# A change to a kernel

A Trainium2 kernel in raw Bass. Each change is traced through the code before it is run; then its result is given, and at the end why.

## The inputs

The reference program's inputs, by name, type and shape:

~~~text
x: float32 [6250, 256]
src: int32 [100000]
dst: int32 [100000]
edge_weight1: float32 [100000, 1]
L0_gnn_mW1: float32 [513, 256]
L0_gnn_mb1: float32 [256]
L0_gnn_ln_g: float32 [256]
L0_gnn_ln_b: float32 [256]
L0_gnn_mW2: float32 [256, 256]
L0_gnn_mb2: float32 [256]
L0_gnn_uW1: float32 [512, 256]
L0_gnn_ub1: float32 [256]
L0_gnn_uW2: float32 [256, 256]
L0_gnn_ub2: float32 [256]
L0_ffn_router_w: float32 [8, 256]
L0_ffn_w1: float32 [8, 256, 256]
L0_ffn_b1: float32 [8, 256]
L0_ffn_w2: float32 [8, 256, 256]
L0_ffn_b2: float32 [8, 256]
~~~

## The kernel

This version passes the check below. Parts that the changes do not touch are left out, as marked.

~~~python
from contextlib import ExitStack
import numpy as np
import concourse.bass as bass
from concourse import mybir
from concourse.alu_op_type import AluOpType as ALU
f32, bf16, i32 = mybir.dt.float32, mybir.dt.bfloat16, mybir.dt.int32
i16 = mybir.dt.int16
ACT = mybir.ActivationFunctionType
AX = mybir.AxisListType
P = 128
N, D, E, X = 6250, 256, 100000, 8
KC = D // P
NB = 125
BK = N // NB
EC = E // NB
CQ = 4
CF = 2 * CQ
GC = 50
NG = EC // GC
SB = 10
NS = GC // SB
# ... lines 22 to 26 left out
G = ((E + NG * BK * (CQ - 1)) // CQ + BK * (CT - 1)) // CT
PAIRS = -(-G // 2)
TB = 4
# ... lines 30 to 43 left out
assert BK * NB == N and EC * NB == E and NG * GC == EC and NS * SB == GC
# ... lines 45 to 47 left out
CB = 2
NC = GC // CB
# ... lines 50 to 77 left out
    last = (n - 1) // unroll
# ... lines 79 to 93 left out
def wait(eng, sem, value):
    if isinstance(value, int) and value <= 0:
        return
    eng.wait_ge(sem, value)
# ... lines 98 to 101 left out
def gnn_moe_kernel(nc, x, src, dst, edge_w, mW1, mb1, ln_g, ln_b, mW2, mb2, uW1, ub1, uW2, ub2,
                   router_w, w1, b1, w2, b2, out):
    ctx = ExitStack()
    with ctx:
        def sb(name, shape, dt=f32):
            return ctx.enter_context(nc.sbuf_tensor(name, shape, dt))
        def sem(name):
            return ctx.enter_context(nc.semaphore(name))
        ctx.enter_context(nc.allow_non_contiguous_dma(reason="small vectors laid along partitions"))
        recd = nc.dram_tensor("edge_records", (CH + NG * SPARE, CF), f32).ap()
# ... lines 112 to 134 left out
        ps = ctx.enter_context(nc.psum_tensor("ps", [P, 8, 512], f32))
        at = [0]
        def cut(floats, shape=None, dt=f32, restart=False, **dims):
# ... lines 138 to 151 left out
        def chunks(dt=f32):
            return cut(NG * BX, "p (g b) -> p g b", dt=dt, g=NG)
        nchi = chunks(i32)
        at[0] = 0
        nch, lc, before, delta, step_of, lcp, fresh = [chunks() for _ in range(7)]
        sel = [chunks() for _ in range(2)]
        ring_end = RI * SB * (P + 2 * LO)
        nchi = cut(NG * BX, "p (g b) -> p g b", dt=i32, g=NG)
        dsum = cut(NG * KQ, "p (g k) -> p g k", g=NG)
        jj = cut(NG * KQ, "p (g k) -> p g k", g=NG)
# ... lines 162 to 164 left out
        hi1 = cut(RI * SB * P, "p (r c n) -> p r c n", r=RI, c=SB)
        lov = cut(RI * SB * 2 * LO, "p (r c n f) -> p r c n f", r=RI, c=SB, n=LO)
        assert at[0] == ring_end
        lo1 = cut(2 * SB * LO // 2, "p (r c n) -> p r c n", dt=bf16, r=2, c=SB)
        prod = cut(2 * GC // NS * BK, "p (r c b) -> p r c b", r=2, c=SB)
        val = cut(EC * 2, "p (c f) -> p c f", f=2)
        onesf = cut(P)
        onesh = cut(P // 2, dt=bf16)
        trib = cut(P // 2, dt=bf16)
        pick = cut(NC, dt=bf16)[:, 0:2 * NC - 1]
        ahead = cut(NC + 1, dt=bf16)[:, 0:NC]
        spare = cut(NG)
# ... lines 177 to 201 left out
        tt = cut(NG * BK // 2, "p (g b) -> p g b", dt=bf16, g=NG)
        home = cut(NG * KQ, "p (g k) -> p g k", dt=i32, g=NG)
        ohb = ablk[:, :, :, :].rearrange("p b k n -> p (b k n)")
        ohl = rec[:, :, :].rearrange("p g f -> p (g f)").bitcast(bf16)
        def one_hot(g):
            flat = ohb[:, g * GC * BK:(g + 1) * GC * BK] if g < NG - 1 else ohl[:, 0:GC * BK]
            return flat.rearrange("p (c b) -> p c b", c=GC)
        prods = prod.rearrange("p r c b -> p (r c b)")
# ... lines 210 to 224 left out
        passed_pool = sem("passed_pool")
        passed_dve = sem("passed_dve")
        passed_act = sem("passed_act")
        src_in = sem("src_in")
        edges_in = sem("edges_in")
        x_in = sem("x_in")
        w_in = sem("w_in")
        w2_in = sem("w2_in")
        consts = sem("consts")
        zeros_set = sem("zeros_set")
        zeros_out = sem("zeros_out")
        pads_set = sem("pads_set")
        rk = sem("vector_chain")
        tri_ready = sem("tri_ready")
        oh_ready = sem("block_one_hots")
        cnt_ps = sem("counts_summed")
        tt_ps = sem("column_counts")
        tt_ready = sem("column_counts_copied")
        lc_ready = sem("chunk_starts")
        blk_ready = sem("blk_ready")
        blk_out = sem("blk_out")
        blk_in = sem("blk_in")
# ... lines 247 to 252 stand in the diff
        stat_mean = sem("row_means")
        stat_sq = sem("row_spreads")
        scat = [sem(f"scattered{i}") for i in range(RG)]
        scat_done = sem("scat_done")
        recl_in = sem("records_in")
        rows_ready = sem("rows_ready")
        rows_out = sem("rows_out")
        cols_ready = sem("columns_ready")
        cols_tr = sem("columns_turned")
        rel_copied = sem("rel_copied")
        dst_copied = sem("dst_copied")
        var_ready = sem("var_ready")
        std_ready = sem("std_ready")
        wcol_ready = sem("wcol_ready")
        wcol_out = sem("wcol_out")
        wcol_in = sem("wcol_in")
        w2g_ready = sem("w2g_ready")
        w2m_ready = sem("w2m_ready")
        bias_set = sem("bias_set")
        bias_ready = sem("bias_parts")
        hn_coef = sem("hn_coefficients")
        hn_ready = sem("hn_ready")
        hn_tr = sem("hn_tr")
        hnT_ready = sem("hnT_ready")
        ab_ready = sem("ab_ready")
# ... lines 278 to 283 left out
        u_ps = sem("u_ps")
        u_copied = sem("u_copied")
        u_stored = [sem("u_stored0"), sem("u_stored1")]
        LATE = BK - NG * NS // 2
        MID = BK - 2
        uouts = [uout, prods[:, 0:KC * 2 * NB].rearrange("p (k u n) -> p k u n", k=KC, u=2)]
        def late(t):
            return t >= BK - LATE
# ... lines 292 to 301 left out
        with nc.Block() as block:
            @block.sync
            def _(sp):
# ... lines 305 to 343 left out
                for t in range(BK - LATE):
                    stores(t)
                sp.wait_ge(sorted_ps, EC // SB)
                sp.dma_start(W2raw.rearrange("p (k n) -> p k n", k=KC),
                             mW2.rearrange("(k p) n -> p k n", p=P)).then_inc(w2_in, 16)
                for t in range(BK - LATE, MID):
# ... lines 350 to 370 left out
            def _(pool):
# ... lines 372 to 376 left out
                nc.gpsimd.memset(onesh, 1.0).then_inc(consts, 1)
                nc.gpsimd.memset(pick, 0.0).then_inc(consts, 1)
                nc.gpsimd.memset(ahead, 0.0).then_inc(consts, 1)
                nc.gpsimd.memset(tt[0:65], 0.0).then_inc(consts, 1)
# ... lines 381 to 384 left out
                nc.gpsimd.iota(jj, pattern=[[0, NG], [P, KQ]], base=0, channel_multiplier=1,
                               allow_small_or_imprecise_dtypes=True).then_inc(consts, 1)
                nc.gpsimd.iota(spare, pattern=[[SPARE, NG]], base=CH, channel_multiplier=0,
# ... lines 388 to 395 left out
                def after(ins):
                    made[0] += 1
                    ins.then_inc(bias_set, 1)
                    pool.wait_ge(bias_set, made[0])
                pool.wait_ge(w_in, 16 * 8)
                o, h = slice(0, 1), slice(0, 65)
                after(nc.gpsimd.tensor_copy(wcp[o, 0], w1c[o]))
                after(nc.gpsimd.tensor_tensor(w1c[o], w1c[o], wcp[o, 0], ALU.subtract))
                after(nc.gpsimd.tensor_copy(wcp[o, 1], w1c[o]))
                after(nc.gpsimd.tensor_tensor(w1c[o], w1c[o], wcp[o, 1], ALU.subtract))
                nc.gpsimd.tensor_copy(wcp[o, 2], w1c[o]).then_inc(wcol_ready, 1)
                after(nc.gpsimd.memset(mbp[h], 0.0))
                for k in range(3):
                    row = slice(32 * k, 32 * k + 1)
                    after(nc.gpsimd.tensor_copy(part[h], mb1b[h]))
                    nc.gpsimd.tensor_copy(mbp[row], part[row]).then_inc(bias_ready, 1)
                    pool.wait_ge(bias_ready, k + 1)
                    if k < 2:
                        after(nc.gpsimd.tensor_tensor(mb1b[h], mb1b[h], part[h], ALU.subtract))
                pool.wait_ge(home_ready, 1)
                pool.wait_ge(zeros_out, 64)
                for g in range(NG):
# ... lines 418 to 423 stand in the diff
                for i in range(RG):
                    pool.wait_ge(scat[i], 16 * KQ * (NG // RG))
                for p in TPARTS:
                    nc.gpsimd.dma_start(recl[p], recd[0:CH, :].rearrange("(t r) f -> t (r f)", t=TP)[p]).then_inc(recl_in, 16)
                pool.sem_inc(scat_done, 1)
                nc.gpsimd.memset(tabrow[:, 0:PADT], 0).then_inc(pads_set, 1)
                nc.gpsimd.memset(tabdve[:, 0:PADD], 0).then_inc(pads_set, 1)
            @block.vector
            def _(dve):
                done = [0]
                def link(ins):
                    done[0] += 1
                    ins.then_inc(rk, 1)
                    dve.wait_ge(rk, done[0])
                v = nc.vector
                def block_one_hots(g):
                    cols = blkf[e, g * GC:(g + 1) * GC]
                    v.tensor_tensor(one_hot(g)[e], cols.unsqueeze(2).to_broadcast([NB, GC, BK]),
                                    iota_f[e, 0:BK].unsqueeze(1).to_broadcast([NB, GC, BK]),
                                    ALU.is_equal).then_inc(oh_ready, 1)
                dve.wait_ge(src_in, 16)
                link(v.tensor_copy(srcf[e], srci[e]))
                link(v.tensor_scalar(blkf[e], srcf[e], -float(NB // 2), 1.0 / NB, ALU.add, ALU.mult))
# ... lines 447 to 449 left out
                for g in range(NG - 1):
                    block_one_hots(g)
                dve.wait_ge(zeros_out, 64)
                block_one_hots(NG - 1)
                v.tensor_copy(ahead[0:NC, :], tri[0:NC, 0:NC]).then_inc(tri_ready, 1)
                v.tensor_copy(trib, tri).then_inc(tri_ready, 1)
                for p in (32, 64):
                    v.memset(ahead[p:p + 1, :], float(CQ)).then_inc(tri_ready, 1)
                dve.wait_ge(edges_in, 32)
                link(v.scalar_tensor_tensor(out=relf[e], in0=blkf[e], scalar=-float(NB), in1=srcf[e],
                                            op0=ALU.mult, op1=ALU.add))
                link(v.tensor_scalar(relf[e], relf[e], 1.0, float(1 << 13), ALU.add, ALU.mult))
# ... lines 462 to 466 left out
                link(v.tensor_scalar(nchi[:, :, 0:BK].rearrange("p (h g) b -> p h g b", h=2),
                                     ps[:, 0:2, 0:NG // 2 * BK].rearrange("p h (g b) -> p h g b", g=NG // 2),
# ... lines 469 to 473 left out
                link(v.tensor_tensor_scan(lc.rearrange("p g b -> p (g b)"), fresh.rearrange("p g b -> p (g b)"),
                                          nch.rearrange("p g b -> p (g b)"), 0.0, ALU.mult, ALU.add))
# ... lines 476 to 480 left out
                v.tensor_copy(tt[32:33], step_of[32:33, :, 0:BK]).then_inc(lc_ready, 1)
                v.tensor_tensor(tt[64:65], lc[64:65, :, 0:BK], step_of[64:65, :, 0:BK], ALU.subtract).then_inc(lc_ready, 1)
                dve.wait_ge(lc_ready, 2)
                link(v.memset(before[:, 0, :], 0.0))
                for g in range(1, NG):
                    link(v.tensor_tensor(before[:, g, :], before[:, g - 1, :], nch[:, g - 1, :], ALU.add))
                link(v.tensor_tensor(tot, before[:, NG - 1, 0:BK], nch[:, NG - 1, 0:BK], ALU.add))
                link(v.tensor_scalar(ntilei, tot, float(CT - 1), None, ALU.add))
                link(v.tensor_scalar(ntilei, ntilei, 5, None, ALU.arith_shift_right))
                link(v.tensor_copy(ntile, ntilei))
                link(v.tensor_tensor_scan(start, onesf[:, 0:BK], ntile, 0.0, ALU.mult, ALU.add))
                link(v.tensor_tensor(start, start, ntile, ALU.subtract))
                ge = cmp.rearrange("p (k b) -> p k b", k=TABP)
                link(v.tensor_tensor(ge, start.unsqueeze(1).to_broadcast([P, TABP, BK]),
                                     gidx.unsqueeze(2).to_broadcast([P, TABP, BK]), ALU.is_le))
                link(v.tensor_reduce(out=tblk, in_=ge, axis=AX.X, op=ALU.add))
                v.tensor_scalar(tblki[:, 0], tblk, -1.0, float(3 * D), ALU.add, ALU.mult).then_inc(blk_ready, 1)
                v.tensor_scalar(tblki[:, 1], tblk, -1.0, float(D), ALU.add, ALU.mult).then_inc(blk_ready, 1)
                link(v.tensor_tensor(delta, before, lc, ALU.subtract))
                link(v.tensor_scalar(start, start, float(CT), None, ALU.mult))
                link(v.tensor_tensor(delta[:, :, 0:BK], delta[:, :, 0:BK], start.unsqueeze(1).to_broadcast([P, NG, BK]), ALU.add))
                link(v.tensor_copy(delta[:, :, BK], spare))
                link(v.tensor_copy(step_of[:, :, 0], delta[:, :, 0]))
                link(v.tensor_tensor(step_of[:, :, 1:BX], delta[:, :, 1:BX], delta[:, :, 0:BK], ALU.subtract))
                link(v.tensor_scalar(lcp, lc, pidn[:, 0:1], None, ALU.subtract))
                for k in range(KQ):
                    link(v.scalar_tensor_tensor(out=sel[k % 2], in0=lcp, scalar=float(P * k), in1=step_of,
                                                op0=ALU.is_le, op1=ALU.mult))
                    link(v.tensor_reduce(out=dsum[:, :, k], in_=sel[k % 2], axis=AX.X, op=ALU.add))
                link(v.tensor_tensor(home, dsum, jj, ALU.add))
                dve.sem_inc(home_ready, 1)
# ... lines 512 to 527 stand in the diff
                    link(v.tensor_scalar(ti[e], qi[e], 9, 2, ALU.arith_shift_right, ALU.logical_shift_left))
                    link(v.tensor_scalar(loi[e], qi[e], CQ - 1, None, ALU.bitwise_and))
                def split_b():
                    link(v.tensor_copy(hif[e], hii[e]))
                    link(v.tensor_tensor(lof[e], loi[e], ti[e], ALU.add))
                def operands(g, s):
                    m = g * NS + s
                    r = m % RI
                    wait(dve, sorted_ps, m - RI + 1)
                    wait(dve, lov_ready, m - 1)
                    cols = slice(s * SB, (s + 1) * SB)
                    v.tensor_tensor(lo1[e, m % 2], lof[e, cols].unsqueeze(2).to_broadcast([NB, SB, LO]),
                                    iota_f[e, 0:LO].unsqueeze(1).to_broadcast([NB, SB, LO]), ALU.is_equal).then_inc(rk, 1)
                    done[0] += 1
                    one = done[0]
                    v.tensor_tensor(hi1[e, r], hif[e, cols].unsqueeze(2).to_broadcast([NB, SB, P]),
                                    iota_f[e, :].unsqueeze(1).to_broadcast([NB, SB, P]), ALU.is_equal).then_inc(rk, 1)
                    done[0] += 1
                    dve.wait_ge(rk, one)
                    v.tensor_tensor(lov[e, r], lo1[e, m % 2].unsqueeze(3).to_broadcast([NB, SB, LO, 2]),
                                    val[e, g * GC + s * SB:g * GC + (s + 1) * SB, :].unsqueeze(2).to_broadcast([NB, SB, LO, 2]),
                                    ALU.mult).then_inc(lov_ready, 1)
                def second(t):
                    dve.wait_ge(b_copied, 2 * (t + 1))
                    wait(dve, c3_ready, t)
                    v.tensor_tensor(atmp[e], ps[e, ab_bank(t), 0:D], ablk[e, t, 0], ALU.subtract).then_inc(a_taken, 1)
                def third(t):
                    dve.wait_ge(c2_ready, t + 1)
                    v.tensor_tensor(ablk[e, t, 2], atmp[e], ablk[e, t, 1], ALU.subtract).then_inc(c3_ready, 1)
                def node_parts(m):
                    if m % 2 == 1 and m >= 3:
                        second((m - 3) // 2)
                    if m % 2 == 0 and m >= 4:
                        third((m - 4) // 2)
                dve.wait_ge(bias_ready, 3)
                dve.wait_ge(stat_sq, BK)
# ... lines 564 to 590 stand in the diff
                dve.wait_ge(w2_in, 16)
                for k in range(KC):
                    v.tensor_scalar(W2g[:, k], W2raw[:, k * D:(k + 1) * D], lng[:, k:k + 1], None,
                                    ALU.mult).then_inc(w2g_ready, 1)
                    v.tensor_scalar(lnbb[:, k], onesf, lnb[:, k:k + 1], None, ALU.mult).then_inc(w2g_ready, 1)
                dve.wait_ge(w2m_ready, 1)
                for k in range(KC):
                    v.scalar_tensor_tensor(out=W2c[:, k], in0=ps[:, 0, 0:D], scalar=-1.0 / D, in1=W2g[:, k],
                                           op0=ALU.mult, op1=ALU.add)
                link(v.tensor_tensor(b2c[:, :], b2c[:, :], ps[:, 1, 0:D], ALU.add))
                for t in range(BK - 5, MID):
                    third(t - 1)
                    second(t)
                dve.wait_ge(recl_in, 32)
                pairs = recl.rearrange("p (n f) -> p n f", f=2)
                link(v.tensor_copy(packi, pairs[:, :, 0]))
                link(v.tensor_scalar(relt.bitcast(i32), packi, 13, None, ALU.arith_shift_right))
                link(v.tensor_scalar(packi, packi, (1 << 13) - 1, None, ALU.bitwise_and))
                link(v.tensor_copy(dstt, packi))
                link(v.tensor_scalar(relt, relt.bitcast(i32), -1.0, None, ALU.add))
                dve.sem_inc(cols_ready, 1)
                v.tensor_copy(rowf[:, 0], relt).then_inc(rows_ready, 1)
                link(v.tensor_copy(rowf[:, 1], pairs[:, :, 1]))
# ... lines 614 to 628 left out
            def _(act):
                for h in range(2):
                    act.wait_ge(tt_ps, NG // 2 * (h + 1))
                    nc.scalar.activation(tt[0:NC, NG // 2 * h:NG // 2 * (h + 1), :],
                                         ps[0:NC, 6 + h, 0:NG // 2 * BK].rearrange("p (g b) -> p g b", b=BK),
# ... lines 634 to 645 left out
                def turned(t):
                    act.wait_ge(hn_tr, t + 1)
                    nc.scalar.activation(agg[:, t, 0:KC * NB], ps[:, u_bank(t), 0:KC * NB], ACT.Copy).then_inc(hnT_ready, 1)
                def update_half(t):
                    act.wait_ge(u_ps, t + 1)
# ... lines 651 to 654 left out
                def halves(t):
                    act.wait_ge(ab_ready, t + 1)
                    act.wait_ge(rank_taken, NS * (min((3 * D * (t + 1) - 1) // (GC * BK), NG - 2) + 1))
# ... lines 658 to 677 left out
                for m in range(NG * NS):
                    if m % NS == NS - 1:
                        g = m // NS
# ... lines 681 to 687 left out
                            second(t - 1)
                    else:
                        normal(t + 1)
                        update_half(t)
                        halves(t)
                normal(BK - LATE + 1)
                turned(BK - LATE)
                for t in range(BK - LATE, BK):
                    if t == MID:
                        act.wait_ge(cols_tr, 1)
                        for h in range(2):
                            nc.scalar.activation(rec[:, :, 0].rearrange("p (t k) -> p k t", k=TR)[:, 4 * h:4 * h + 4, :],
                                                 ps[:, h, 0:4 * TP].rearrange("p (k t) -> p k t", k=4),
                                                 ACT.Copy).then_inc(rel_copied, 1)
                    if t + 1 < BK:
                        turned(t + 1)
                    second(t - 1)
                    if t + 2 < BK:
                        normal(t + 2)
                    update_half(t)
                    halves(t)
                second(BK - 1)
# ... lines 710 to 732 stand in the diff
                    h, at_g = g // (NG // 2), g % (NG // 2) * BK
                    for c in range(GC):
                        w = NC - 1 - c // CB
                        last = t_.matmul(ps[0:NC, 6 + h, at_g:at_g + BK], pick[e, w:w + NC], one_hot(g)[e, c, :],
                                         start=(c == 0), stop=(c == GC - 1))
                    last.then_inc(tt_ps, 1)
                for h in range(2):
                    pe.wait_ge(tt_ready, h + 1)
                    t_.matmul(ps[:, h, 0:NG // 2 * BK], onesh[0:NC, :],
                              tt[0:NC, NG // 2 * h:NG // 2 * (h + 1), :].rearrange("p g b -> p (g b)"),
                              start=True, stop=True).then_inc(cnt_ps, 1)
                def turn(t):
                    pe.wait_ge(hn_ready, t + 1)
                    if not late(t - 1):
                        wait(pe, u_copied, t)
                    elif late(t - 2):
                        pe.wait_ge(u_copied, t - 1)
                    else:
                        pe.wait_ge(staged, NG)
                    for k in range(KC):
                        last = t_.transpose(ps[:, u_bank(t), k * NB:(k + 1) * NB], agg[e, t, k * P:(k + 1) * P], ident[e, e])
                    last.then_inc(hn_tr, 1)
                def products(t):
                    hT = agg[:, t, 0:KC * NB].rearrange("p (k n) -> p k n", k=KC)
                    pe.wait_ge(hnT_ready, t + 1)
                    for f in range(KC):
                        for k in range(KC):
                            last = t_.matmul(ps[:, u_bank(t), D + f * NB:D + (f + 1) * NB], uW1h[:, k, f * P:(f + 1) * P], hT[:, k, :],
                                             start=(k == 0), stop=(k == KC - 1))
                    last.then_inc(u_ps, 1)
                    last = t - late(t - 1)
                    wait(pe, a_taken, last)
                    wait(pe, b_copied, 2 * last)
                    for k in range(KC):
                        t_.matmul(ps[e, ab_bank(t), :], hT[:, k, :], W1ab[:, k, :], start=(k == 0), stop=False)
# ... lines 768 to 780 stand in the diff
                        pe.wait_ge(lov_ready, m + 1)
                        r = m % RI
                        for c in range(SB):
                            last = t_.matmul(ps[:, 5, 0:2 * LO], hi1[e, r, c, :],
                                             lov[e, r, c].rearrange("p n f -> p (n f)"),
                                             start=(s + c == 0), stop=(s * SB + c == GC - 1))
                        last.then_inc(sorted_ps, 1)
                        if m % 2 == 0:
# ... lines 789 to 794 stand in the diff
                    products(t)
                pe.wait_ge(w2g_ready, 2 * KC)
                for k in range(KC):
                    nc.tensor.matmul(ps[:, 0, 0:D], onesf, W2g[:, k], start=(k == 0), stop=(k == KC - 1))
                for k in range(KC):
                    last = nc.tensor.matmul(ps[:, 1, 0:D], lnbb[:, k], W2raw[:, k * D:(k + 1) * D],
                                            start=(k == 0), stop=(k == KC - 1))
                last.then_inc(w2m_ready, 1)
                for t in range(BK - 5, MID):
                    turn(t + 1)
                    products(t)
                pe.wait_ge(cols_ready, 1)
                for q, cols in enumerate((relt, dstt)):
                    for k in range(TR):
                        last = t_.transpose(ps[:, 2 * q + k // 4, k % 4 * TP:(k % 4 + 1) * TP], cols[:, k * P:(k + 1) * P],
                                            ident[0:TP, 0:TP])
                    last.then_inc(cols_tr, 1)
                for t in range(MID, BK):
                    if t + 1 < BK:
                        turn(t + 1)
                    products(t)
                pe.wait_ge(dst_copied, 2)
        RE, RB, RS, RT, RO, RQ = 4, 8, 8, 4, 2, 8
# ... lines 818 to 836 left out
        def messages():
            n_pairs, n_tails = PAIRS, TAILS
            own = []
            def sem(name):
                own.append(nc.alloc_semaphore(name=name))
                return own[-1]
# ... lines 843 to 857 left out
            with nc.Block() as block:
                @block.sync
                def _(sp):
                    def step(m):
                        r = m.mod(RO)
                        wait(sp, pe_steps, m.of(TB, TB - RO * TB))
                        cols = bass.ds(m.of(2 * TB * P), 2 * TB * P)
                        sp.dma_start(ohT[0:NB, r], srcd[0, cols].partition_broadcast(NB)).then_inc(rows_in[r], 16)
                        sp.dma_start(ohT[NB:P, r], wtd[:, cols]).then_inc(rows_in[r], 16)
                    pipeline(sp, n_tails, 0, RO, step, peel=2)
                @block.gpsimd
                def _(pool):
                    def gather(m):
# ... lines 871 to 874 left out
                        for u in range(2):
                            c = (r * 2 + u)
                            pool.indirect_dma_start(bg[:, r, u, :], None, dstd,
                                                    bass.IndirectOffsetOnAxis(ap=stage_i[:, c:c + 1], axis=0)).then_inc(gath[r], 16)
# ... lines 879 to 883 left out
                def _(dve):
# ... lines 885 to 897 left out
                    def norm(b, k, last):
# ... lines 899 to 906 left out
                        if k == 0:
                            ins = v.scalar_tensor_tensor(out=tmp, in0=ssum[:, now], scalar=1.0 / D ** 2, in1=ssum[:, now],
                                                         op0=ALU.mult, op1=ALU.mult)
                        elif k == 1:
                            ins = v.scalar_tensor_tensor(out=var, in0=ssq[:, now], scalar=1.0 / D, in1=tmp,
                                                         op0=ALU.mult, op1=ALU.subtract)
# ... lines 913 to 916 left out
                        elif k == 4:
                            ins = v.tensor_scalar(y.bitcast(i32), seed, -1.0, MAGIC, ALU.mult, ALU.add)
                        elif k == 5:
                            ins = v.tensor_scalar(hvar, var, -0.5, None, ALU.mult)
                        elif t == 0:
                            ins = v.tensor_tensor(tmp, y, y, ALU.mult)
                        elif t == 1:
                            ins = v.tensor_tensor(tmp, tmp, hvar, ALU.mult)
                        else:
                            ins = v.scalar_tensor_tensor(out=y, in0=tmp, scalar=1.5, in1=y, op0=ALU.add, op1=ALU.mult)
# ... lines 927 to 941 left out
                    def step(m):
# ... lines 943 to 961 left out
                        if z.within(n_pairs):
# ... lines 963 to 965 left out
                            for u in range(2):
                                last = v.scalar_tensor_tensor(out=zb[:, u], in0=ps[:, 5 + s, u * D:(u + 1) * D],
                                                              scalar=rstd[:, z.mod(RQ), u:u + 1], in1=b2c[:, :],
                                                              op0=ALU.mult, op1=ALU.add)
# ... lines 970 to 976 left out
                        if z.within(n_pairs):
                            v.tensor_tensor(eh[:, z.mod(RE)], iota_n[:, :].unsqueeze(1).to_broadcast([P, 2, NB]),
                                            rec[:, bass.ds(z.of(2), 2), 0:1].to_broadcast([P, 2, NB]),
# ... lines 980 to 1015 left out
                def _(pe):
                    t_ = nc.tensor
                    regs = [t_.alloc_register(f"block_of_tile{j}") for j in range(16)]
                    offs = [None] * 16
                    ablkf = ablk[:, :, :, :].rearrange("p b k n -> p (b k n)")
                    def enter(it):
                        if isinstance(it, int) and 8 * it >= n_pairs:
                            return
                        t_.load(regs, tabrow[0:1, bass.ds(it * 16 + PADT, 16)])
                        offs[:] = [t_.snap(r, min_val=0, max_val=(BK - 1) * 3 * D) for r in regs]
                    def step(m):
                        if m.within(n_pairs):
# ... lines 1028 to 1031 left out
                            for u in range(2):
                                o = offs[2 * m.mod(8) + u]
                                c = (2 * m.mod(TB) + u) * P
                                for k in range(3):
                                    last = t_.matmul(ps[:, 1 + s, u * D:(u + 1) * D], ohT[:, m.mod(8) // TB, c:c + P],
                                                     ablkf[:, bass.ds(o + k * D, D)], start=(k == 0), stop=(k == 2))
                        a = m - LM
                        if a.within(n_pairs):
# ... lines 1040 to 1042 left out
                            for u in range(2):
                                for k in range(KC):
                                    last = t_.matmul(ps[:, 5 + s, u * D:(u + 1) * D], sT[:, a.mod(RT), u, k], W2c[:, k],
                                                     start=(k == 0), stop=(k == KC - 1))
                        a = m - LX
                        if a.within(n_pairs):
# ... lines 1049 to 1051 left out
                            for u in range(2):
                                for k in range(KC):
                                    c = (u * KC + k) * P
                                    last = t_.transpose(ps[:, 3 + s, c:c + P], sa[:, a.mod(RS), u, k * P:(k + 1) * P], ident[:, :])
                        a = m - LG
                        if a.within(n_pairs):
# ... lines 1058 to 1060 left out
                            for u in range(2):
                                last = t_.matmul(ps[0:NB, (7, 0)[a.mod(2)], u * D:(u + 1) * D], eh[:, a.mod(RE), u], msg[:, a.mod(2), u],
# ... lines 1063 to 1099 left out
        cut(0, restart=True)
# ... lines 1101 to 1149 left out
        with nc.Block() as block:
# ... lines 1151 to 1199 left out
            def _(dve):
                v = nc.vector
                v.tensor_scalar(xscale[n_], mv1[n_, :, 1], 1.0, None, ALU.add).then_inc(xcoef, 1)
                v.scalar_tensor_tensor(out=xshift[n_], in0=mv1[n_, :, 0], scalar=-1.0, in1=mv1[n_, :, 1],
                                       op0=ALU.mult, op1=ALU.mult).then_inc(xcoef, 1)
                dve.wait_ge(xcoef, 2)
                def step(m):
                    s = m.mod(RP)
                    a = m - UT
                    if a.within(NP2):
                        dve.wait_ge(rstd3_ready, a.of(1, 1))
                        both = bass.ds(a.of(2), 2)
                        v.scalar_tensor_tensor(out=mv3[n_, both, 0], in0=pair3[a.mod(2)][n_, :, 0], scalar=-1.0,
                                               in1=mv3[n_, both, 1], op0=ALU.mult, op1=ALU.mult).then_inc(mv3_ready, 1)
# ... lines 1214 to 1242 left out
                    if m.within(NP2):
                        dve.wait_ge(xp_in[s], m.per(RP, 32, 32))
                        for u in range(2):
                            t = bass.ds(m.of(2, u), 1)
                            last = v.scalar_tensor_tensor(out=xh[m.mod(RH)][n_, u], in0=xp[s][n_, u], scalar=xscale[n_, t],
                                                          in1=ub2b[n_, :], op0=ALU.mult, op1=ALU.add)
# ... lines 1249 to 1294 left out
            def _(pe):
                t_ = nc.tensor
                pe.wait_ge(uw_in, 64)
                for k in range(KC):
                    last = t_.transpose(ps[:, 7, k * X:(k + 1) * X], rwr[0:X, k * P:(k + 1) * P], ident[0:X, 0:X])
                last.then_inc(rw_tr, 1)
                pe.wait_ge(rwT_ready, 1)
                def transposes(bank, rows, done):
                    for u in range(2):
                        for k in range(KC):
                            c = k * 2 * NB + u * NB
                            last = t_.transpose(ps[:, bank, c:c + NB], rows[n_, u, k * P:(k + 1) * P], ident[n_, n_])
                    last.then_inc(done, 1)
                def step(m):
# ... lines 1309 to 1314 left out
                    if a.within(NP2):
                        pe.wait_ge(y1_ready, a.of(1, 1))
                        wait(pe, x1_ready, a.of(1, 0))
                        for u in range(2):
                            for k in range(KC):
                                last = t_.matmul(ps[n_, 4, u * D:(u + 1) * D], y1T[a.mod(RP)][:, k, u * NB:(u + 1) * NB], uW2s[:, k],
# ... lines 1321 to 1323 left out
                    if a.within(NP2):
                        pe.wait_ge(aggT_ready, a.of(1, 1))
                        wait(pe, y1b_ready, a.of(1, 0))
                        for f in range(KC):
                            for k in range(KC):
                                last = t_.matmul(ps[:, 2, f * 2 * NB:(f + 1) * 2 * NB], uW1s[:, k, f * P:(f + 1) * P],
# ... lines 1330 to 1332 left out
                    if a.within(NP2):
                        pe.wait_ge(tT_ready, a.of(1, 1))
                        wait(pe, lg_ready, a.of(1, 0))
                        for u in range(2):
                            for k in range(KC):
                                last = t_.matmul(ps[n_, 5, u * X:(u + 1) * X], tT[a.mod(2)][:, k, u * NB:(u + 1) * NB], rws[:, k],
# ... lines 1339 to 1346 left out
        cut(0, restart=True)
# ... lines 1348 to 1373 left out
        with nc.Block() as block:
# ... lines 1375 to 1395 left out
            def _(dve):
                v = nc.vector
                done = [0]
                def link(ins):
                    done[0] += 1
                    ins.then_inc(tk, 1)
                    dve.wait_ge(tk, done[0])
                def wide(a):
                    return a[n_].unsqueeze(2).to_broadcast([NB, BK, X])
                iow = iox[n_].unsqueeze(1).to_broadcast([NB, BK, X])
                dve.wait_ge(iox_ready, 6)
                link(v.tensor_reduce(out=m1[n_], in_=lg[n_], axis=AX.X, op=ALU.max))
                v.tensor_tensor(lg[n_], lg[n_], wide(m1), ALU.subtract).then_inc(sh_ready, 1)
                dve.wait_ge(ex_ready, 1)
                link(v.tensor_reduce(out=rsum[n_], in_=pr[n_], axis=AX.X, op=ALU.add))
                link(v.reciprocal(rsum[n_], rsum[n_]))
                link(v.tensor_tensor(pr[n_], pr[n_], wide(rsum), ALU.mult))
                for top, oh in ((m1, oh1), (m2, oh2)):
                    link(v.tensor_reduce(out=top[n_], in_=pr[n_], axis=AX.X, op=ALU.max))
                    link(v.tensor_tensor(cand[n_], pr[n_], wide(top), ALU.is_lt))
                    link(v.scalar_tensor_tensor(out=cand[n_], in0=cand[n_], scalar=float(X), in1=iow,
                                                op0=ALU.mult, op1=ALU.add))
                    link(v.tensor_reduce(out=isel[n_], in_=cand[n_], axis=AX.X, op=ALU.min))
                    link(v.tensor_tensor(oh[n_], iow, wide(isel), ALU.is_equal))
                    if oh is oh1:
                        link(v.scalar_tensor_tensor(out=pr[n_], in0=oh[n_], scalar=-2.0, in1=pr[n_],
                                                    op0=ALU.mult, op1=ALU.add))
# ... lines 1423 to 1425 left out
                link(v.tensor_tensor(m1[n_], m1[n_], rsum[n_], ALU.mult))
                link(v.tensor_tensor(m2[n_], m2[n_], rsum[n_], ALU.mult))
                for k, oh in ((0, oh1), (1, oh2)):
                    link(v.tensor_copy(taken[n_, :, k, :], oh[n_].rearrange("p t e -> p e t")))
                v.tensor_reduce(out=xcnt[n_], in_=taken[n_].rearrange("p e k t -> p e (k t)"), axis=AX.X,
                                op=ALU.add).then_inc(xcnt_ready, 1)
                takf, slotf = (a.rearrange("p e k t -> p (e k t)") for a in (taken[n_], slot[n_]))
                link(v.tensor_tensor_scan(slotf, onex[n_], takf, 0.0, ALU.mult, ALU.add))
# ... lines 1434 to 1437 left out
                link(v.tensor_tensor_scan(xstart, onex[:, 0:X], xtiles, 0.0, ALU.mult, ALU.add))
                link(v.tensor_tensor(xstart, xstart, xtiles, ALU.subtract))
                link(v.tensor_scalar(xcmp, xstart, pidx, None, ALU.is_le))
                link(v.tensor_reduce(out=xtab, in_=xcmp, axis=AX.X, op=ALU.add))
                v.tensor_scalar(xtabi, xtab, -1.0, float(D), ALU.add, ALU.mult).then_inc(xtab_ready, 1)
                link(v.tensor_scalar(xbase[n_], xstart[n_], float(P), -1.0, ALU.mult, ALU.add))
# ... lines 1444 to 1446 left out
                link(v.tensor_tensor(slot[n_].rearrange("p e k t -> p e (k t)"), slot[n_].rearrange("p e k t -> p e (k t)"),
                                     xbase[n_].unsqueeze(2).to_broadcast([NB, X, K2 * BK]), ALU.add))
                link(v.tensor_tensor(slotf, slotf, takf, ALU.mult))
                link(v.tensor_reduce(out=xposf[n_].rearrange("p k t -> p (k t)"),
                                     in_=slot[n_].rearrange("p e k t -> p (k t) e"), axis=AX.X, op=ALU.add))
# ... lines 1452 to 1457 left out
            def _(pe):
                t_ = nc.tensor
                pe.wait_ge(xcnt_ready, 1)
                t_.matmul(ps[:, 4, 0:X], tri2[n_, :], xcnt[n_], start=True, stop=True).then_inc(xpre_ready, 1)
                t_.matmul(ps[:, 5, 0:X], ones2[n_], xcnt[n_], start=True, stop=True).then_inc(xpre_ready, 1)
# ... lines 1463 to 1465 left out
        cut(0, restart=True)
# ... lines 1467 to 1494 left out
        with nc.Block() as block:
# ... lines 1496 to 1505 left out
            def _(pool):
# ... lines 1507 to 1510 left out
                def route(m):
                    r = m.mod(RS)
                    wait_apart(pool, ts_ready, m.of(1, 1), passed_pool)
                    for k in range(K2):
                        pool.indirect_dma_start(xsd, bass.IndirectOffsetOnAxis(ap=tslot[:, r, k:k + 1], axis=0),
                                                ts[:, r, k], None).then_inc(ts_out[r], 16)
                pipeline(pool, BK, 0, RS, route)
                def step(m):
                    y = m - L2
                    if y.within(XP):
                        r = y.mod(RY)
                        wait_apart(pool, yb_ready, y.of(1, 1), passed_pool)
                        for u in range(2):
                            pool.indirect_dma_start(yd, bass.IndirectOffsetOnAxis(ap=xsr[:, y.mod(RX), u, D:XW], axis=0),
# ... lines 1525 to 1529 left out
            def _(dve):
                v = nc.vector
                def route(m):
# ... lines 1533 to 1536 left out
                    v.tensor_scalar(ts[n_, r, :, 0:D], agg[n_, t, :].to_broadcast([NB, K2, D]),
                                    mv3[n_, t, 1], mv3[n_, t, 0], ALU.mult, ALU.add).then_inc(ts_parts, 1)
# ... lines 1539 to 1592 left out
            def _(pe):
                t_ = nc.tensor
                regs = [t_.alloc_register(f"expert_of_tile{j}") for j in range(2 * (RX + L2))]
                offs = [None] * (2 * (RX + L2))
                def enter(it):
                    for j in range(2 * L2):
                        t_.reg_mov(regs[j], 0 if isinstance(it, int) and it == 0 else regs[2 * RX + j])
                    t_.load(regs[2 * L2:], tabrow[0:1, bass.ds(it * (2 * RX) + PADT, 2 * RX)])
                    offs[:] = [t_.snap(r, min_val=0, max_val=(X - 1) * D) for r in regs]
                def step(m):
                    b = m.c % RX if isinstance(m.it, int) else m.c - RX
                    if m.within(XP):
# ... lines 1605 to 1607 left out
                        for u in range(2):
                            for k in range(KC):
                                c = (u * KC + k) * P
                                last = t_.transpose(ps[:, 0, c:c + P], xs[:, r, u, k * P:(k + 1) * P], ident[:, :])
                        last.then_inc(xs_tr, 1)
                    a = m - L1
                    if a.within(XP):
                        pe.wait_ge(xsT_ready, a.of(1, 1))
                        wait(pe, hb_ready, a.of(1, 0))
                        for u in range(2):
                            o = offs[2 * (b + L2 - L1) + u]
                            for k in range(KC):
                                c = (u * KC + k) * P
                                last = t_.matmul(ps[:, 1, u * D:(u + 1) * D], xsT[:, a.mod(2), c:c + P], w1f[:, k, bass.ds(o, D)],
# ... lines 1622 to 1624 left out
                    if a.within(XP):
                        pe.wait_ge(hT_ready, a.of(1, 1))
                        wait(pe, yb_ready, a.of(1, 0))
                        for u in range(2):
                            o = offs[2 * b + u]
                            for k in range(KC):
                                c = (u * KC + k) * P
                                last = t_.matmul(ps[:, 3, u * D:(u + 1) * D], hT[:, a.mod(2), c:c + P], w2f[:, k, bass.ds(o, D)],
# ... lines 1633 to 1635 left out
                    if a.within(XP):
                        pe.wait_ge(hg_ready, a.of(1, 1))
                        wait(pe, hT_ready, a.of(1, 0))
                        for u in range(2):
                            for k in range(KC):
                                c = (u * KC + k) * P
                                last = t_.transpose(ps[:, 2, c:c + P], hg[:, a.mod(2), u, k * P:(k + 1) * P], ident[:, :])
# ... lines 1643 to 1645 left out
        cut(0, restart=True)
# ... lines 1647 to 1651 left out
        with nc.Block() as block:
# ... lines 1653 to 1674 left out
            def _(dve):
                v = nc.vector
                def step(m):
# ... lines 1678 to 1680 left out
                    for k in range(K2):
                        for u in range(2):
# ... lines 1683 to 1686 left out
                            v.scalar_tensor_tensor(out=acc[n_, r, u], in0=yin[n_, r, u, k], scalar=(m1, m2)[k][n_, t],
                                                   in1=before, op0=ALU.mult, op1=ALU.add).then_inc(acc_add, 1)
# ... lines 1689 to 1705 left out
~~~

## The check

Each version is built for the chip and then run in the instruction-level simulator with its race detector on. The run must end, and the outputs must be finite and agree with the reference within bounds. A version can fail by a data race, a semaphore race, a deadlock, NaN or inf, wrong values, a read of memory that it has not written, or a refusal by the build. The simulator fills memory that was never written with NaN and refuses most reads of bytes that still belong to an earlier tile.

## Change 1, to the kernel above

~~~diff
--- before.py
+++ after.py
@@ -247,6 +247,7 @@
         home_ready = sem("chunk_homes")
         rank_ps = sem("positions_summed")
         rank_taken = sem("positions_taken")
+        pos_ready = sem("positions_added_up")
         lov_ready = sem("sort_operands")
         sorted_ps = sem("columns_sorted")
         staged = sem("chunks_staged")
@@ -418,6 +419,9 @@
                     i = g % RG
                     pool.wait_ge(staged, g + 1)
                     for k in range(KQ):
+                        if g == NG - 1 and k > 0:
+                            t = BK - LATE + (k - 1) // 3
+                            pool.wait_ge((u_ps, ab_ready, hn_tr)[(k - 1) % 3], (t + 1, t + 1, t + 3)[(k - 1) % 3])
                         nc.gpsimd.indirect_dma_start(
                             recd, bass.IndirectOffsetOnAxis(ap=home[:, g, k:k + 1], axis=0),
                             stage[:, i, k * CF:(k + 1) * CF], None).then_inc(scat[i], 16)
@@ -512,16 +516,18 @@
                 qi, hii, ti, loi = small
                 pos, hif, lof = spot
                 made = [0]
-                def positions(g):
-                    dve.wait_ge(rank_ps, g + 1)
-                    for s in range(NS + 1):
-                        if s < NS:
-                            v.tensor_tensor(prod[e, s % 2], one_hot(g)[e, s * SB:(s + 1) * SB, :],
-                                            ps[e, s, 0:SB * BK].rearrange("p (c b) -> p c b", c=SB),
-                                            ALU.mult).then_inc(rank_taken, 1)
-                        if s > 0:
-                            dve.wait_ge(rank_taken, g * NS + s)
-                            link(v.tensor_reduce(out=pos[e, (s - 1) * SB:s * SB], in_=prod[e, (s - 1) % 2], axis=AX.X, op=ALU.add))
+                def take(g, s):
+                    m = g * NS + s
+                    dve.wait_ge(rank_ps, m + 1)
+                    wait(dve, pos_ready, m - 1)
+                    v.tensor_tensor(prod[e, s % 2], one_hot(g)[e, s * SB:(s + 1) * SB, :],
+                                    ps[e, s, 0:SB * BK].rearrange("p (c b) -> p c b", c=SB),
+                                    ALU.mult).then_inc(rank_taken, 1)
+                def add_up(g, s):
+                    dve.wait_ge(rank_taken, g * NS + s + 1)
+                    v.tensor_reduce(out=pos[e, s * SB:(s + 1) * SB], in_=prod[e, s % 2], axis=AX.X, op=ALU.add).then_inc(pos_ready, 1)
+                def whole(g):
+                    dve.wait_ge(pos_ready, (g + 1) * NS)
                     link(v.tensor_copy(qi[e], pos[e]))
                 def split_a():
                     link(v.tensor_scalar(hii[e], qi[e], 2, P - 1, ALU.arith_shift_right, ALU.bitwise_and))
@@ -564,27 +570,39 @@
                 link(v.tensor_scalar(mv1[e, :, 0], negm[e], -1.0, None, ALU.mult))
                 link(v.tensor_scalar(mv1[e, :, 1], sqs[e], 1.0 / D, None, ALU.mult))
                 v.tensor_scalar(mv1[e, :, 1], mv1[e, :, 1], EPS, None, ALU.add).then_inc(var_ready, 1)
-                positions(0)
+                for s in range(NS):
+                    take(0, s)
+                    if s > 1:
+                        add_up(0, s - 2)
+                add_up(0, NS - 2)
+                add_up(0, NS - 1)
+                whole(0)
                 dve.wait_ge(std_ready, 1)
                 link(v.reciprocal(mv1[e, :, 1], mv1[e, :, 1]))
                 v.tensor_tensor(sqs[e], negm[e], mv1[e, :, 1], ALU.mult).then_inc(hn_coef, 1)
                 split_a()
                 split_b()
                 for g in range(NG):
-                    for s in range(NS - 2):
+                    more = g + 1 < NG
+                    for s in range(NS):
                         operands(g, s)
+                        if more and s < NS - 2:
+                            if s > 0:
+                                add_up(g + 1, s - 1)
+                            take(g + 1, s)
                         node_parts(g * NS + s)
-                    if g + 1 < NG:
-                        positions(g + 1)
-                    operands(g, NS - 2)
-                    node_parts(g * NS + NS - 2)
-                    if g + 1 < NG:
-                        split_a()
-                    operands(g, NS - 1)
-                    node_parts(g * NS + NS - 1)
-                    if g + 1 < NG:
-                        dve.wait_ge(lov_ready, (g + 1) * NS)
-                        split_b()
+                        if more and s == NS - 3:
+                            take(g + 1, NS - 2)
+                        if more and s == NS - 2:
+                            add_up(g + 1, NS - 3)
+                            take(g + 1, NS - 1)
+                            add_up(g + 1, NS - 2)
+                            add_up(g + 1, NS - 1)
+                            whole(g + 1)
+                            split_a()
+                        if more and s == NS - 1:
+                            dve.wait_ge(lov_ready, (g + 1) * NS)
+                            split_b()
                 for t in range(BK - LATE - 1, BK - 5):
                     third(t - 1)
                     second(t)
@@ -710,23 +728,19 @@
             @block.tensor
             def _(pe):
                 t_ = nc.tensor
-                def position_sums(g):
-                    wait(pe, rank_taken, g * NS)
-                    for s in range(NS):
-                        for j in range(s * NS, s * NS + NS):
-                            t_.matmul(ps[:, s, (j - s * NS) * CB * BK:(j + 1 - s * NS) * CB * BK],
-                                      ahead[0:65, j:j + 1].to_broadcast([65, P]),
-                                      tt[0:65, g, :].unsqueeze(1).to_broadcast([65, CB, BK]), start=(j == s * NS), stop=False)
-                    for s in range(NS):
-                        cols = ps[:, s, 0:SB * BK].rearrange("p (c r b) -> p c r b", r=CB, b=BK)
-                        t_.matmul(cols[:, :, 1, :], onesh[e, :],
-                                  one_hot(g)[e, s * SB:(s + 1) * SB, :].rearrange("p (c r) b -> p c r b", r=CB)[:, :, 0, :],
-                                  start=False, stop=False)
-                    for s in range(NS):
-                        last = t_.matmul(ps[:, s, 0:SB * BK], trib[e, :],
-                                         one_hot(g)[e, s * SB:(s + 1) * SB, :].rearrange("p c b -> p (c b)"),
-                                         start=False, stop=True)
-                    last.then_inc(rank_ps, 1)
+                def position_sums(g, s):
+                    wait(pe, rank_taken, (g - 1) * NS + s + 1)
+                    for j in range(s * NS, s * NS + NS):
+                        t_.matmul(ps[:, s, (j - s * NS) * CB * BK:(j + 1 - s * NS) * CB * BK],
+                                  ahead[0:65, j:j + 1].to_broadcast([65, P]),
+                                  tt[0:65, g, :].unsqueeze(1).to_broadcast([65, CB, BK]), start=(j == s * NS), stop=False)
+                    cols = ps[:, s, 0:SB * BK].rearrange("p (c r b) -> p c r b", r=CB, b=BK)
+                    t_.matmul(cols[:, :, 1, :], onesh[e, :],
+                              one_hot(g)[e, s * SB:(s + 1) * SB, :].rearrange("p (c r) b -> p c r b", r=CB)[:, :, 0, :],
+                              start=False, stop=False)
+                    t_.matmul(ps[:, s, 0:SB * BK], trib[e, :],
+                              one_hot(g)[e, s * SB:(s + 1) * SB, :].rearrange("p c b -> p (c b)"),
+                              start=False, stop=True).then_inc(rank_ps, 1)
                 pe.wait_ge(consts, 14)
                 for g in range(NG):
                     pe.wait_ge(oh_ready, g + 1)
@@ -768,13 +782,13 @@
                     t_.matmul(ps[e, ab_bank(t), 0:D], onesh[0:65, e], mbp[0:65], start=False, stop=True).then_inc(ab_ready, 1)
                 pe.wait_ge(tri_ready, 4)
                 pe.wait_ge(lc_ready, 2)
-                position_sums(0)
+                for g in range(2):
+                    for s in range(NS):
+                        position_sums(g, s)
                 pe.wait_ge(u_in, 16)
                 pe.wait_ge(w_in, 16 * 8)
                 pe.wait_ge(bias_ready, 3)
                 for g in range(NG):
-                    if g + 1 < NG:
-                        position_sums(g + 1)
                     wait(pe, staged, g)
                     for s in range(NS):
                         m = g * NS + s
@@ -789,6 +803,10 @@
                             turn(m // 2)
                         else:
                             products(m // 2)
+                        if g + 2 < NG and s > 0:
+                            position_sums(g + 2, s - 1)
+                    if g + 2 < NG:
+                        position_sums(g + 2, NS - 1)
                 turn(BK - LATE)
                 for t in range(BK - LATE, BK - 5):
                     turn(t + 1)
~~~

### Trace

1. The diff, hunk by hunk.
 - Hunk 1: one new semaphore, `pos_ready`.
 - Hunk 2 (pool): for `g == NG - 1`, `k > 0`, a wait on `u_ps`, `ab_ready` or `hn_tr` before each indirect scatter from `stage`.
 - Hunk 3 (vector): `positions(g)` becomes `take(g, s)` (reads PSUM bank `s` and `one_hot(g)`, writes `prod[s % 2]`, increments `rank_taken`), `add_up(g, s)` (reads `prod[s % 2]`, writes `pos`, increments `pos_ready`) and `whole(g)` (`pos` to `qi`).
 - Hunk 4 (vector): the order of calls, a prologue for chunk 0 and a loop interleaving chunk g+1 with `operands(g, s)`.
 - Hunk 5 (tensor): `position_sums(g, s)` handles one bank per call, waits on `rank_taken`, and increments `rank_ps` per bank instead of per chunk.
 - Hunks 6 and 7 (tensor): chunks 0 and 1 are summed up front; chunk g+2 is summed inside loop g.

2. Constants: BK = 6250/125 = 50, EC = 800, GC = 50, NG = 16, SB = 10, NS = 5, NC = 25. `LATE` = 50 - 40 = 10, `MID` = 48. There are 80 steps m = 5g + s.

3. Semaphore units. Is any reader of `rank_ps` still counting chunks? The printed waiter is `dve.wait_ge(rank_ps, m + 1)`, per bank, and the producer's `.then_inc(rank_ps, 1)` is per bank. `rank_taken` counted per bank before and still does, so the ACT wait `NS * (min(...) + 1)` keeps its meaning: all five takes of a chunk.

4. PE prologue. `wait(pe, rank_taken, (g - 1) * NS + s + 1)` gives -4..0 for g = 0, so nothing is emitted. For g = 1 it gives 1..5: bank s is refilled only after take(0, s) has read it. The wait is on the completion increment of that take, so a PE write against a VectorE read of one bank is kept apart. The Trainium skill's PSUM page makes the first matmul's clear cover its whole bank on the quadrants it writes; each group here stays in its own bank, with `start=(j == s * NS)` first. Groups do not share a bank.

5. Vector prologue, by hand. The code is:
 `for s in range(NS): take(0, s)` followed by `if s > 1: add_up(0, s - 2)`.
 Inside `take`: `m = g * NS + s`, `dve.wait_ge(rank_ps, m + 1)`, `wait(dve, pos_ready, m - 1)`.
 - s = 0: m = 0; `rank_ps` >= 1; the `pos_ready` value is -1, skipped because `wait` returns for `value <= 0`. The product goes into prod[0]. No `add_up`.
 - s = 1: m = 1; `rank_ps` >= 2; the `pos_ready` value is 0, skipped. The product goes into prod[1]. `s > 1` is false, so no `add_up`.
 - s = 2: m = 2; `rank_ps` >= 3; `pos_ready` value 1, so `eng.wait_ge(pos_ready, 1)` is emitted. Only after it and the multiply does `add_up(0, 0)` come.

6. Question: has anything raised `pos_ready` to 1 when the vector queue reaches that wait? The semaphore is created by hunk 1, and the only printed increment is `.then_inc(pos_ready, 1)` in `add_up`. `add_up` is first called at s = 2 after `take(0, 2)`. The vector stream therefore waits for an increment carried by its own later instruction. The Trainium skill's architecture page gives each engine its own instruction stream and program counter, and its PSUM page calls the VectorE queue strict FIFO; an instruction behind the wait cannot run ahead of it. `pos_ready` stays 0.

7. Could the helper `add_up` have been reached before, through the earlier code? The lines ahead of the prologue define functions and run the statistics; the old `positions(0)` is the replaced call. `take` and `add_up` are new names, and neither is called before the prologue in printed code. The stall stands on every schedule.

8. What follows the stall: `rank_taken` reaches 2 (takes 0 and 1). PE passes `position_sums(1, 0)` and `position_sums(1, 1)`, then `position_sums(1, 2)` waits for `rank_taken` >= 3. PE stops before its main loop. `sorted_ps` never rises, the pool waits at `staged >= 1`, and SP's `sp.wait_ge(sorted_ps, EC // SB)` cannot pass. No engine can release DVE.

9. The main loop has the other order: `add_up(g + 1, s - 1)` comes before `take(g + 1, s)` for s = 1, 2. For chunk 1 at s = 2: m = 7, need 6; adds 0..4 of chunk 0 plus (1, 0) and (1, 1) give 7. Take (1, 3): m = 8, need 7, held. Take (1, 4): m = 9, need 8; `add_up(1, 2)` precedes it, giving 8. This loop has no self-wait of that kind.

10. Reuse of `prod[s % 2]` across chunks: take(g, 4) and take(g+1, 0) both use prod[0], while take(g+1, 0) waits only for 5(g+1) - 1. `whole(g)` has already waited for `pos_ready` >= 5(g+1) on the same queue, so that reuse closes.

11. PE loop: after step (g, s), `position_sums(g + 2, s - 1)` needs `rank_taken` >= 5(g+1) + s, that is take(g+1, s-1). That take is issued in vector iteration s-1 for s-1 < 3, at the end of s = 2 for the fourth, and in s = 3 for the fifth. The vector's own needs, such as `second` at m = 2t + 3 on products at m = 2t + 1, lag PE. No cycle there.

12. Pool waits: `KQ` is in left-out lines. `lo` is `qi & 3` plus `(qi >> 9) * 4`, and chunk capacity (6250 + 150)/4 = 1600 over 128 suggests 13. Then k runs to 12, t = 43, and the largest wait is `hn_tr` >= 46, met by turn(45) in the PE loop `range(BK - LATE, BK - 5)`, which precedes the waits on `recl_in` work. This rests on an inferred `KQ`, and the finding does not depend on it.

13. Could a data race be met before the stall? The takes of banks 0 and 1 wait for `rank_ps`, the refills wait for `rank_taken`, and these takes write prod[0] and prod[1] once each. `ps` banks 0 and 1 held the counts until `lc_ready`, which PE still awaits. Nothing unordered appears among the operations that run first.

14. Weighing: the certain fault, met first on every schedule, is `wait(dve, pos_ready, 1)` in `take(0, 2)` ahead of `add_up(0, 0)` in the same in-order stream. The remaining rearrangement looks sound, but it is never reached. The forecast is a deadlock in the first block.

Verdict before the run: it deadlocks (chance of passing: 2 in 100).

### Result

The version deadlocked.

~~~text
DeadlockException: Deadlock detected!
simulate(): machine quiescent with 46 timeline(s) still parked — deadlock:
  core 0 I-1222: parked on SemWait { wait: SyncWait { sync_type: semaphore, id: 125, ant_name: Some("positions_added_up"), wait_mode: sem_ge_imm, wait_value: Some(1), wait_reg: None }, receive_overhead_ns: 7 }
  core 0 I-2912: parked on SemWait { wait: SyncWait { sync_type: semaphore, id: 152, ant_name: Some("hn_coefficients"), wait_mode: sem_ge_imm, wait_value: Some(1), wait_reg: None }, receive_overhead_ns: 8 }
  core 0 I-362: parked on SemWait { wait: SyncWait { sync_type: semaphore, id: 128, ant_name: Some("chunks_staged"), wait_mode: sem_ge_imm, wait_value: Some(1), wait_reg: None }, receive_overhead_ns: 8 }
  core 0 I-4409: parked on SemWait { wait: SyncWait { sync_type: semaphore, id: 124, ant_name: Some("positions_taken"), wait_mode: sem_ge_imm, wait_value: Some(3), wait_reg: None }, receive_overhead_ns: 29 }
[cut]
~~~

## Trying a fix

Steps 5 and 6 found this fault: I-1222, parked on `positions_added_up` >= 1, is the wait in `take(0, 2)`, and I-4409, parked on `positions_taken` >= 3, is the refill that step 8 leaves stalled. The prologue must issue `add_up(0, s - 2)` before `take(0, s)`.

~~~diff
--- before.py
+++ after.py
@@ -572,7 +572,7 @@
                 v.tensor_scalar(mv1[e, :, 1], mv1[e, :, 1], EPS, None, ALU.add).then_inc(var_ready, 1)
                 for s in range(NS):
-                    take(0, s)
                     if s > 1:
                         add_up(0, s - 2)
+                    take(0, s)
                 add_up(0, NS - 2)
                 add_up(0, NS - 1)
~~~

Takes 2, 3 and 4 need `pos_ready` at 1, 2 and 3, and exactly that many sums now precede them; the last two raise it to 5 for `whole(0)`. The main loop already adds before it takes. No space or semaphore is added. The remaining risk is a fault the stall hid, in the refilled banks, the waits before the last scatters, whose `KQ` is left out, or buffers reused late. Recounted orders show no cycle, so passing is likely. Chance of passing: 85 in 100.

The patched version passed the check.

The run confirms the order in the simulator; the patched version was not run on a chip. The patch cures the fault: the wait on `pos_ready` stays and still guards `prod[e, s % 2]`. It gives up no overlap, since take 2 reuses `prod[0]` and cannot precede the first sum. No other printed place needs the mend. The pool's new waits passed only together with the rest and are not proven alone.

## Why change 1 failed

An engine must not wait for an increment that only a later instruction of its own queue carries. The rule comes from the code together with the Trainium skill's pages on the architecture and PSUM, which give each engine its own instruction stream and call the VectorE queue strict FIFO. Before the change, `positions` passed each sum through `link` before the next product took the same buffer. A chip would hang as well (not run).

The trace in hindsight. The forecast was right, and steps 5 and 6 decided it. Step 8's stop of PE matches the message.

Step 12 inferred `KQ`, whose definition is in left-out lines. The patched version keeps the pool waits and the main loop unchanged, so the run settles that those do not deadlock in the simulator.

To carry over. When an engine waits on a semaphore that only its own instructions raise, run the first trips of the prologue and of the loop, and check that enough increments for each emitted wait are issued earlier in the same queue.
